# A change to a kernel

A Trainium2 kernel in raw Bass. Each change is traced through the code before it is run; then its result is given, and at the end why.

## The inputs

The reference program's inputs, by name, type and shape:

~~~text
L0_attn_x: float32 [8, 1024, 256]
L0_attn_Wq: float32 [256, 128]
L0_attn_Wk: float32 [256, 128]
L0_attn_Wv: float32 [256, 256]
L0_attn_Wg: float32 [256, 256]
L0_attn_Wgk1: float32 [256, 16]
L0_attn_Wgk2: float32 [16, 128]
L0_attn_bgk2: float32 [128]
L0_attn_Wout: float32 [256, 256]
L0_attn_rms_w: float32 [64]
L0_ffn_ln1_w: float32 [256]
L0_ffn_ln2_w: float32 [256]
L0_ffn_wq: float32 [256, 256]
L0_ffn_wk: float32 [256, 256]
L0_ffn_wv: float32 [256, 256]
L0_ffn_wo: float32 [256, 256]
L0_ffn_gate_w: float32 [8, 256]
L0_ffn_w1: float32 [8, 512, 256]
L0_ffn_w2: float32 [8, 256, 512]
L0_ffn_w3: float32 [8, 512, 256]
~~~

## The kernel

This version passes the check below. Parts that the changes do not touch are left out, as marked.

~~~python
from contextlib import ExitStack
import concourse.bass as bass
from concourse import mybir
def stage_semaphore(nc, stage, name):
    sem = nc.alloc_semaphore(name)
    stage.semaphores.append(sem)
    return sem
class Stage(ExitStack):
    def __init__(self, nc):
        super().__init__()
        self.nc, self.semaphores = nc, []
    def __exit__(self, *error):
# ... lines 13 to 17 left out
def gla_and_projections(nc, ctx, x, Wq, Wk, Wv, Wg, Wgk1, Wgk2, bgk2, Wout, rms_w,
                        ln1_w, wq, wk, wv, x1y_d, qk_d, v_d, n_batches=8):
    P, D, T = 128, 256, 4
    HT = P * T
    C = 32
# ... lines 23 to 26 left out
    ALU, ACT, AX = mybir.AluOpType, mybir.ActivationFunctionType, mybir.AxisListType
    def sb(name, shape, dt=f32):
        return ctx.enter_context(nc.sbuf_tensor("a_" + name, shape, dt))
# ... lines 30 to 36 left out
    ident, ones = sb("ident", [P, P]), sb("ones", [P, P])
# ... lines 38 to 54 left out
    S = sb("S", [P, NC + 1, DV])
# ... lines 56 to 67 left out
    hi, lo = sb("hi", [P, 4, HT], f32r), sb("lo", [P, 4, HT], f32r)
# ... lines 69 to 72 left out
    names = ("w_in", "consts0", "consts", "filled", "wT_ps", "wT_done", "x_in0", "x_in1", "st_done", "mv_done", "rstd_done",
# ... lines 74 to 78 left out
             "qk2_ps", "hi_done", "lo_done", "v2_ps", "v_done", "rstd_eps", "rs_eps", "roots_eps", "stored", "store_free", "zero",
# ... lines 80 to 95 left out
    def _(sp):
# ... lines 97 to 109 left out
        def body(n, half, b, b_next, more, more2):
# ... lines 111 to 114 left out
            for which in (0, 1):
                sp.wait_ge(s["lo_done"], n * 4 + (3, 5)[which])
                for part, buf in ((0, hi), (1, lo)):
# ... lines 118 to 127 left out
    def _(act):
# ... lines 129 to 169 left out
        def body(n, half, b, b_next, more, more2):
# ... lines 171 to 188 left out
            for j in range(4):
                act.wait_ge(s["qk2_ps"], n * 4 + (j + 1))
                A.copy(hi[:, j], p_g[:, j]).then_inc(s["hi_done"], 1)
# ... lines 192 to 200 left out
    def _(dve):
        V_ = nc.vector
# ... lines 203 to 221 left out
        def normalise(f, r):
            dve.wait_ge(s["rstd_done"], f + 1)
            for t in range(T):
                last = V_.tensor_scalar(xn[:, t], xin[:, r, t], mv[:, t, 0:1], rstd[:, t:t + 1], ALU.subtract, ALU.mult)
# ... lines 226 to 230 left out
        def running_sums(f):
# ... lines 232 to 235 left out
            V_.tensor_scalar(zm[:], zm[:], 1.0 / 16.0, -3.0, ALU.mult, ALU.max).then_inc(s["g1"], 1)
            dve.wait_ge(s["g1"], f + 1)
            V_.tensor_tensor_scan(cum[:], keep[:], zm[:], 0.0, ALU.mult, ALU.add).then_inc(s["cum_done"], 1)
# ... lines 239 to 244 left out
        def decayed(f):
# ... lines 246 to 248 left out
            V_.tensor_tensor(kt[:], k_s[:], e_out[:], ALU.mult)
            last = V_.tensor_tensor(qt[:], q_s[:], e_in[:], ALU.mult)
# ... lines 251 to 256 left out
        def states(f, half, chunks):
            dve.wait_ge(s["inc_ps"], f + 1)
            for c in chunks:
# ... lines 260 to 266 left out
                V_.scalar_tensor_tensor(S[:, c + 1], S[:, c], decay[:, c:c + 1], p_f[:, c % 4, (c // 4) * DV:(c // 4 + 1) * DV],
                                        ALU.mult, ALU.add).then_inc(s["S_step"], 1)
# ... lines 269 to 274 left out
        for j in range(3):
            dve.wait_ge(s["wT_ps"], j + 1)
# ... lines 277 to 303 left out
        def body(n, half, b, b_next, more, more2):
# ... lines 305 to 308 left out
            V_.reduce_sum(ss[:], o2[:].rearrange("p t (h v) -> p (t h) v", h=H), AX.X).then_inc(s["ss_done"], 1)
# ... lines 310 to 314 left out
            V_.tensor_tensor(ov, ov, rs[:].rearrange("p (a o) -> p a o", o=1).to_broadcast([P, T * H, DV]), ALU.mult).then_inc(s["on_done"], 1)
            dve.wait_ge(s["on_done"], n1)
            V_.tensor_tensor(o_s[:], o_s[:], G[half][:], ALU.mult).then_inc(s["og_done"], 1)
# ... lines 318 to 335 left out
            for t in range(T):
                last = V_.tensor_scalar(xr[:, t], x1y[:, t, 0], mvb[:, t, 0:1], roots[:, 1, t:t + 1], ALU.subtract, ALU.mult)
# ... lines 338 to 340 left out
            for k in range(2):
                dve.wait_ge(s["xrT_done"], n * 2 + (k + 1))
                V_.scalar_tensor_tensor(xrTl[:, k], p_g[:, 2 + k], ln1w_s[:, k:k + 1], xrT[:, k].bitcast(f32), ALU.mult, ALU.subtract).then_inc(s["xrTl_done"], 1)
# ... lines 344 to 347 left out
            for j in (0, 1):
                dve.wait_ge(s["hi_done"], n * 4 + (j + 1))
                V_.tensor_tensor(lo[:, j], p_g[:, j], hi[:, j].bitcast(f32), ALU.subtract).then_inc(s["lo_done"], 1)
            if more2:
                normalise(n + 2, half)
            for j in (2, 3):
                dve.wait_ge(s["hi_done"], n * 4 + (j + 1))
                V_.tensor_tensor(lo[:, j], p_g[:, j], hi[:, j].bitcast(f32), ALU.subtract).then_inc(s["lo_done"], 1)
            for t in range(T):
                last = V_.tensor_scalar(x1y[:, t, 1], x1y[:, t, 0], mvb[:, t, 0:1], roots[:, 0, t:t + 1], ALU.subtract, ALU.mult)
# ... lines 358 to 362 left out
    def _(pool):
        g = nc.gpsimd
        g.memset(ident[:], 0.0)
# ... lines 366 to 368 left out
        g.affine_select(out=ident[:], in_=ident[:], compare_op=ALU.not_equal, fill=1.0, base=0, pattern=[[-1, P]], channel_multiplier=1)
        m4 = mask[:].rearrange("p (t c j) -> p t c j", c=4, j=C)
        g.affine_select(out=m4, in_=m4, compare_op=ALU.is_ge, fill=0.0, base=0, pattern=[[0, T], [-C, 4], [0, C]], channel_multiplier=1).then_inc(s["zero"], 1)
        pool.wait_ge(s["zero"], 2)
        g.affine_select(out=m4, in_=m4, compare_op=ALU.is_ge, fill=0.0, base=0, pattern=[[0, T], [C, 4], [1, C]], channel_multiplier=-1).then_inc(s["consts0"], 1)
# ... lines 374 to 383 left out
        def hats(f):
# ... lines 385 to 387 left out
            g.tensor_tensor(kh[:], k_s[:], e_tail[:], ALU.mult).then_inc(s["hats"], 1)
            pool.wait_ge(s["exps"], f + 1)
            g.tensor_tensor(qh[:], q_s[:], e_cum[:], ALU.mult).then_inc(s["hats"], 1)
# ... lines 391 to 393 left out
        def body(n, half, b, b_next, more, more2):
# ... lines 395 to 400 left out
            g.tensor_scalar(roots[:, 1], mvb[:, :, 1], 1.0 + EPS, EPS * EPS, ALU.mult, ALU.add).then_inc(s["roots_eps"], 1)
# ... lines 402 to 407 left out
    def _(pe):
        mm, tr = nc.tensor.matmul, nc.tensor.transpose
        pe.wait_ge(s["w_in"], 14 * 16)
        pe.wait_ge(s["consts"], 1)
        for j in range(3):
            for k in range(2):
                for m in range(2):
                    last = tr(p_g[:, j, k * D + m * P:k * D + (m + 1) * P], w_raw[:, j, m, k * P:(k + 1) * P], ident[:])
            last.then_inc(s["wT_ps"], 1)
        pe.wait_ge(s["wT_done"], 3)
        for k in range(2):
            last = tr(p_g[0:16, 3, k * P:(k + 1) * P], Wgk1_s[:, k, :], ident[:])
        last.then_inc(s["gk_ps"], 1)
        pe.wait_ge(s["gk1T_done"], 1)
        for k in range(2):
            last = mm(p_g[:, 3, k * P:(k + 1) * P], Wgk1T[:, k * P:(k + 1) * P], Wgk2_s[:], start=True, stop=True)
        last.then_inc(s["gk_ps"], 1)
        pe.wait_ge(s["front_done"], 1)
        def product(out, wide, x, w, low_ready=None):
            terms = [(0, 0, 0), (0, 0, 1), (0, 1, 0), (0, 1, 1), (1, 0, 0), (1, 0, 1)]
            for i, (px, pw, k) in enumerate(terms):
# ... lines 429 to 431 left out
                last = mm(out, a, b, start=(i == 0), stop=(i == 5))
            return last
        def transposes(dst, src, done, each=False):
            for k in range(2):
                for t in range(T):
                    last = tr(dst[:, k, t * P:(t + 1) * P], src[:, t, k * P:(k + 1) * P], ident[:])
# ... lines 438 to 452 left out
        def key_transposes(f):
            pe.wait_ge(s["vg_taken"], f * T + 1)
            pe.wait_ge(s["hats"], f * 2 + 1)
            for t in range(T):
                last = tr(p_f[:, 3, t * P:(t + 1) * P], kh[:, t * P:(t + 1) * P], ident[:])
            last.then_inc(s["khT_ps"], 1)
        def chunks(f):
# ... lines 460 to 462 left out
            for t in range(T):
                at = slice(t * P, (t + 1) * P)
                for h in range(H):
                    rows = slice(h * DK, (h + 1) * DK)
                    last = mm(p_f[:, h, at], kt[rows, at], qt[rows, at], start=True, stop=True)
                    if t == T - 1:
                        last.then_inc(s["AT_ps"], 1)
            for c in range(4):
                pe.wait_ge(s["AT_done"], f * T + (c + 1))
                pe.sem_inc(s["pe_turn"], 1)
                for t in range(T):
                    for h in range(H):
                        rows = slice(c * C, (c + 1) * C)
                        last = mm(p_f[h * DK:(h + 1) * DK, c, t * DV:(t + 1) * DV], khat[rows, t, h * DK:(h + 1) * DK],
# ... lines 477 to 482 left out
        def body(n, half, b, b_next, more, more2):
# ... lines 484 to 489 left out
            for t in range(T):
                bank, at = t // 2, (t % 2) * D
                for c in range(4):
                    mm(p_g[c * C:(c + 1) * C, bank, at:at + D], qh[:, t * P + c * C:t * P + (c + 1) * C], Sbd[:, t * 4 + c, :],
                       start=True, stop=False, skip_group_check=True)
                for h in range(H):
                    last = mm(p_g[:, bank, at + h * DV:at + (h + 1) * DV], AT[:, h, t * P:(t + 1) * P], V[:, t, h * DV:(h + 1) * DV],
                              start=False, stop=True, skip_group_check=True)
# ... lines 498 to 504 left out
            for t in range(T):
                bank, at = t // 2, (t % 2) * D
                for k in range(2):
                    last = mm(p_g[:, bank, at:at + D], ogT[:, k, t * P:(t + 1) * P], Wout_s[:, k, :], start=(k == 0), stop=(k == 1))
# ... lines 509 to 527 left out
def softmax_attention(nc, ctx, qk_d, v_d, o_d, rd_d, x1y_d, wo, gate_w, ln2_w, ahead, n_batches=8):
    P, N, KT = 128, 1024, 8
    R = 64
    RING = 4
# ... lines 532 to 537 left out
    ALU, ACT, AX = mybir.AluOpType, mybir.ActivationFunctionType, mybir.AxisListType
    SCALE = 0.25
    def sb(name, shape, dt=f32):
        return ctx.enter_context(nc.sbuf_tensor("b_" + name, shape, dt))
    def sem(name):
        return stage_semaphore(nc, ctx, "b_" + name)
    qst = [sb(f"qst{r}", [P, N], f32r) for r in range(RING)]
    kst = [sb(f"kst{r}", [P, N], f32r) for r in range(RING)]
    vst = [sb(f"vst{r}", [P, KT, 2, 32]) for r in range(RING)]
    ones, zrow = sb("ones", [2, N]), sb("zrow", [2, N])
    ident = sb("ident", [P, P])
# ... lines 549 to 560 left out
    names = ("q_zero", "k_zero", "ident0", "id", *(f"rows{r}" for r in range(RING)), "m_ps", "m_red", "hi_done", "hl_done", "mT_ps",
             "e_ps", "e_done", "pv_done", "oT_done", "o_stored", "o_free", "o_last", "ahead_w", "ahead_o", "ahead_id0", "ahead_id", "ahead_n", "ahead_k", "ahead_f", "den_in", "den_rec", "den_hi", "den_done", "den_out",
             *(f"q_in{r}" for r in range(RING)), *(f"m_in{r}" for r in range(RING)), "start")
# ... lines 564 to 577 left out
    def pairs(eng, body):
        for pair in range(PAIRS):
            body(pair, pair // RING, pair % RING, pair < PAIRS - 1, pair < PAIRS - 2, pair < PAIRS - 3)
    block = ctx.enter_context(nc.Block())
    @block.sync
    def _(sp):
# ... lines 584 to 599 left out
        for r in range(RING):
# ... lines 601 to 622 left out
        def body(pair, i, r, more1, more, more3):
            if more3:
                sp.wait_ge(s["pv_done"], pair * KT + 2)
                load(pair + 3, (r + 3) % RING)
            if more1:
                maxima((r + 1) % 2, (r + 1) % RING, pair * SLOTS + (NEG_AT + 4))
# ... lines 629 to 672 left out
    def _(pool):
        g = nc.gpsimd
        for r in range(RING):
            g.memset(qst[r][:].bitcast(f32), 0.0).then_inc(s["q_zero"], 1)
        g.memset(ident[:], 0.0).then_inc(s["ident0"], 1)
        pool.wait_ge(s["ident0"], 1)
        g.affine_select(out=ident[:], in_=ident[:], compare_op=ALU.not_equal, fill=1.0, base=0, pattern=[[-1, P]], channel_multiplier=1).then_inc(s["id"], 1)
        g.memset(ahead.ident[:], 0.0).then_inc(s["ahead_id0"], 1)
        g.iota(head_i[:], [[1, 16], [0, 16]], base=0, channel_multiplier=-1).then_inc(s["ahead_n"], 1)
        pool.wait_ge(s["ahead_id0"], 1)
        g.affine_select(out=ahead.ident[:], in_=ahead.ident[:], compare_op=ALU.not_equal, fill=1.0, base=0, pattern=[[-1, P]], channel_multiplier=1).then_inc(s["ahead_id"], 1)
        pool.wait_ge(s["ahead_id"], 1)
        def split(pair, half):
# ... lines 686 to 688 left out
            g.tensor_copy(hl[:, :, 0], mxq[half][:]).then_inc(s["hi_done"], 1)
            pool.wait_ge(s["hi_done"], pair + 1)
# ... lines 691 to 704 left out
    def _(dve):
        V_ = nc.vector
        V_.memset(ones[:], 1.0)
        V_.memset(zrow[:], 0.0)
        for r in range(RING):
            V_.memset(kst[r][:].bitcast(f32), 0.0).then_inc(s["k_zero"], 1)
        V_.memset(vst[RING - 1][:], 1.0)
# ... lines 712 to 724 left out
        def reduce(pair, half, j):
# ... lines 726 to 729 left out
            V_.reduce_max(mxq[half][:, h, qt:qt + 1], p_m[j % 2][:], AX.X).then_inc(s["m_red"], 1)
# ... lines 731 to 741 left out
    def _(pe):
        mm, tr = nc.tensor.matmul, nc.tensor.transpose
        pe.wait_ge(s["id"], 1)
        pe.wait_ge(s["start"], 1)
        def max_half(pair, r, half):
# ... lines 747 to 750 left out
            mm(p_m[j % 2][:, kh * 512:(kh + 1) * 512], qst[r][rows(h), qt * P:(qt + 1) * P], kst[r][rows(h), kh * 512:(kh + 1) * 512], start=True, stop=True).then_inc(s["m_ps"], 1)
        def max_transpose(pair, bank):
            pe.wait_ge(s["hl_done"], pair + 2)
            tr(p_e[bank][0:32, 0:P], hl[:].rearrange("p h k c -> p (h k c)").bitcast(f32), ident[:]).then_inc(s["mT_ps"], 1)
        def loaded(r, i):
            pe.wait_ge(s[f"q_in{r}"], i * (16 * LOADS) + 16 * LOADS)
        def values(step, part):
# ... lines 758 to 763 left out
            for h in range(2):
                for a in range(2):
                    last = mm(p_o[32 * (2 * h + a):32 * (2 * h + a) + 32, at:at + 256], vst[step // KT % RING][:, step % KT, h, :],
                              probs[(2 * step + h) % BUFS][:, a * 512 + at:a * 512 + at + 256], start=(step % KT == 0 and part == 0), stop=(step % KT == KT - 1), skip_group_check=True)
            if part == 1:
                last.then_inc(s["pv_done"], 1)
        def max_next(half):
            pair, r = half // 32, half // 32 % RING
            if half % 32 == 0:
                loaded(r, pair // RING)
                if pair < RING:
# ... lines 775 to 780 left out
        for part in range(2):
            for g in range(4):
                mm(p_o[32 * g:32 * g + 32, part * 256:part * 256 + 256], vst[RING - 1][:, 0, 0, :], probs[BUFS - 2][:, 0:256], start=(part == 0), stop=False, skip_group_check=True)
        def body(pair, i, r, more1, more, more3):
            pe.wait_ge(s[f"m_in{r}"], i * 32 + 32)
            def scores(e):
                kt, h, a, u = e // 4, e % 4 // 2, e % 2, slot(e) if more1 else e
                pe.wait_ge(s["e_done"], pair * SLOTS + (u + 1))
                mm(p_e[u % EB][:], kst[r][rows(h), kt * P:(kt + 1) * P], qst[r][rows(h), a * 512:(a + 1) * 512], start=True, stop=True).then_inc(s["e_ps"], 1)
# ... lines 790 to 815 left out
class ProjectionTiles:
    def __init__(self, nc, ctx, ident):
        P, D, HT = 128, 256, 512
        f32, f32r = mybir.dt.float32, mybir.dt.float32r
        def sb(name, shape, dt=f32):
            return ctx.enter_context(nc.sbuf_tensor("c_" + name, shape, dt))
        self.wo_raw, self.gw_raw, self.ln2 = sb("wo_raw", [P, 2, D]), sb("gw_raw", [8, D]), sb("ln2", [P, 2])
        self.ident, self.heads = ident, sb("heads", [32, 2, P], f32r)
# ... lines 824 to 831 left out
def output_projection_and_gate(nc, ctx, ahead, o_d, rd_d, x1y_d, out_d, xg_d, ones_r, lower_r, slots, counts, w1, w3, w2, raw, n_batches=8):
    P, D, T, NE = 128, 256, 4, 8
    HT = P * T
    EPS = 1e-5
    f32, f32r = mybir.dt.float32, mybir.dt.float32r
    ALU, ACT, AX = mybir.AluOpType, mybir.ActivationFunctionType, mybir.AxisListType
    def sb(name, shape, dt=f32):
        return ctx.enter_context(nc.sbuf_tensor("c_" + name, shape, dt))
    wo_raw, gw_raw, ln2, ident, heads, oin, rd, xy = ahead.wo_raw, ahead.gw_raw, ahead.ln2, ahead.ident, ahead.heads, ahead.oin, ahead.rd, ahead.xy
# ... lines 841 to 849 left out
    NT = 2 * n_batches * T
    REGION = NT * P
    C = 2 * T
    i32 = mybir.dt.int32
    whole, lower = sb("whole", [P, P]), sb("lower", [P, P])
    expert_i, expert = sb("expert_i", [P, NE], i32), sb("expert", [P, NE])
    within = sb("within", [P, NE, C + 1])
    chosen = sb("chosen", [P, T, 2])
    hot, cum = [sb(f"hot{r}", [P, NE, C + 1], f32r) for r in range(2)], [sb(f"cum{r}", [P, NE, C + 1], f32r) for r in range(2)]
# ... lines 859 to 863 left out
    names = ("lower_done", "iota_done", "start_done", "raw_in", "chosen_done", "hot_done", "cum_done", "slot_ps", "where_done", "slot_done", "wT_ps", "wT_done", "in0", "in1", "sums_in", "sums_rec", "sums_hi", "sums_done", "sums_out", "rd_ps",  "oin0", "oin1", "rd0", "rd1", "in_free", "oT_done", "h_ps", "h_done", "ms_done", "ms_eps",
# ... lines 865 to 875 left out
    def _(sp):
# ... lines 877 to 895 left out
        for j, src in enumerate((w1[0].rearrange("(a p) d -> p a d", p=P), w3[0].rearrange("(a p) d -> p a d", p=P), w2[0].rearrange("(a p) i -> p a i", p=P))):
            sp.dma_start(raw[j][:].rearrange("p (a d) -> p a d", a=src.shape[1]), src).then_inc(s["raw_in"], 16)
        sp.wait_ge(s["raw_in"], 48)
    @block.gpsimd
    def _(pool):
# ... lines 901 to 904 left out
        g.iota(expert_i[:], [[1, NE]], base=0, channel_multiplier=0).then_inc(s["iota_done"], 1)
# ... lines 906 to 957 left out
    def _(dve):
        V_ = nc.vector
        for n, c in (("in_free", 2), ("ms_done", 1)):
            dve.sem_inc(s[n], c)
        def normalised(n, half, b, before):
# ... lines 963 to 967 left out
            V_.tensor_tensor(oT[half][:], oin[half][:], p1[:], ALU.mult).then_inc(s["oT_done"], 1)
        V_.memset(whole[:], 1.0)
        normalised(0, 0, 0, False)
        dve.wait_ge(s["wT_ps"], 1)
# ... lines 972 to 995 left out
        def count(n):
# ... lines 997 to 1002 left out
            V_.tensor_tensor(hot[r][:, :, 1:], chosen[:].rearrange("p t (k o) -> p o (t k)", o=1).to_broadcast([P, NE, C]),
                             expert[:].rearrange("p (e o) -> p e o", o=1).to_broadcast([P, NE, C]), ALU.is_equal).then_inc(s["hot_done"], 1)
            dve.wait_ge(s["hot_done"], 2 * n + 2)
            V_.tensor_tensor_scan(cum[r][:].rearrange("p e c -> p (e c)"), within[:].rearrange("p e c -> p (e c)"), hot[r][:].bitcast(f32).rearrange("p e c -> p (e c)"), 0.0, ALU.mult, ALU.add).then_inc(s["cum_done"], 1)
            dve.wait_ge(s["cum_done"], n + 1)
            if n + 1 < N:
                V_.tensor_copy(hot[1 - r][:, :, 0], cum[r][:, :, C].bitcast(f32)).then_inc(s["hot_done"], 1)
            else:
                V_.tensor_copy(counts[:], cum[r][:, :, C].bitcast(f32)).then_inc(s["hot_done"], 1)
        def place(n):
            r = n % 2
            dve.wait_ge(s["slot_ps"], n + 1)
            V_.tensor_tensor(where[:], p5[:], hot[r][:, :, 1:].bitcast(f32), ALU.mult).then_inc(s["where_done"], 1)
            dve.wait_ge(s["where_done"], n + 1)
            V_.reduce_sum(slots[:, n * C:(n + 1) * C], where[:].rearrange("p e c -> p c e"), AX.X).then_inc(s["slot_done"], 1)
        def shares(n):
# ... lines 1019 to 1023 left out
            V_.tensor_tensor(xg[n % 3][:, :, D + 1], ed[:], xg[n % 3][:, :, D], ALU.mult).then_inc(s["share_done"], 1)
        dve.wait_ge(s["lower_done"], 1)
        V_.tensor_copy(ones_r[:], whole[:])
# ... lines 1027 to 1029 left out
        V_.tensor_scalar(hot[0][:, :, 0], expert[:], float(REGION // P), None, ALU.mult).then_inc(s["start_done"], 1)
        dve.sem_inc(s["hot_done"], 1)
        def body(n, half, b, b_next, before, after):
# ... lines 1033 to 1058 left out
            for t in range(T):
                i = V_.tensor_scalar(xg[n % 3][:, t, 0:D], h[:, t], r_s[:, t:t + 1], None, ALU.mult)
            i.then_inc(s["xg_done"], 1)
        halves(dve, body)
        place(N - 2)
        choose(N - 1)
        count(N - 1)
        place(N - 1)
        shares(N - 1)
    @block.tensor
    def _(pe):
        mm, tr = nc.tensor.matmul, nc.tensor.transpose
        def spread(n, half, b):
            if b > 0:
                pe.wait_ge(s[f"rd{half}"], b * 32)
            if n > 0:
                pe.wait_ge(s["oT_done"], n)
            for k in range(2):
                i = mm(p1[:, k, :], heads[:, k], rd[half][:], start=True, stop=True)
            i.then_inc(s["rd_ps"], 1)
        spread(0, 0, 0)
        for k in range(2):
            for m in range(2):
                tr(p2[:, 0, k * D + m * P:k * D + (m + 1) * P], wo_raw[:, m, k * P:(k + 1) * P], ident[:])
            i = tr(p2[:, 1, k * NE:(k + 1) * NE], gw_raw[:, k * P:(k + 1) * P], ident[0:NE, 0:NE])
        i.then_inc(s["wT_ps"], 1)
        spread(1, 1, 0)
        pe.wait_ge(s["wT_done"], 1)
        def router_transposes(n, half):
            pe.wait_ge(s["xg_done"], n + 1)
            for t in range(T):
                for k in range(2):
                    i = tr(p3[:, k, t * P:(t + 1) * P], xg[n % 3][:, t, k * P:(k + 1) * P], ident[:])
            i.then_inc(s["xgT_ps"], 1)
        def router(n):
            pe.wait_ge(s["xgT_done"], n + 1)
            for t in range(T):
                for k in range(2):
                    i = mm(p4[:, t, :], xgT[:, k, t * P:(t + 1) * P], gwT[:, k, :], start=(k == 0), stop=(k == 1))
            i.then_inc(s["lg_ps"], 1)
        def places(n):
            r = n % 2
            pe.wait_ge(s["cum_done"], n + 1)
            if n > 0:
                pe.wait_ge(s["where_done"], n)
            mm(p5[:], ones_r[:], cum[r][:, :, 0:C], start=True, stop=False)
            mm(p5[:], lower_r[:], hot[r][:, :, 1:], start=False, stop=True).then_inc(s["slot_ps"], 1)
        def body(n, half, b, b_next, before, after):
            n1 = n + 1
            pe.wait_ge(s["oT_done"], n1)
            for t in range(T):
                if before and t % 2 == 0:
                    pe.wait_ge(s["h_done"], 2 * n - 1 + t // 2)
                for k in range(2):
                    i = mm(p2[:, t // 2, (t % 2) * D:(t % 2 + 1) * D], oT[half][:, k, t * P:(t + 1) * P], woT[:, k, :], start=(k == 0), stop=(k == 1))
            i.then_inc(s["h_ps"], 1)
            if before:
                router_transposes(n - 1, 1 - half)
            if n + 2 < N:
                spread(n + 2, half, b + 1)
            if before:
                router(n - 1)
            if n > 1:
                places(n - 2)
        halves(pe, body)
        router_transposes(N - 1, 1)
        places(N - 2)
        router(N - 1)
        places(N - 1)
def invert_places_and_transpose_weights(nc, ctx, ident, ones_r, lower_r, slots, counts, raw, token_of, pick, expert_of, w1, w3, w2, up_hi, up_lo, w2T, NT, TILES):
    P, D, I, NE = 128, 256, 512, 8
    C2 = 2 * NT
    REGION = NT * P
    f32, i32 = mybir.dt.float32, mybir.dt.int32
    ALU, AX = mybir.AluOpType, mybir.AxisListType
    def sb(name, shape, dt=f32):
        return ctx.enter_context(nc.sbuf_tensor("r_" + name, shape, dt))
# ... lines 1136 to 1142 stand in the diff
    past, ex = sb("past", [P, TILES], mybir.dt.bfloat16), sb("ex", [P, TILES])
    ones_b = sb("ones_b", [NE, P], mybir.dt.bfloat16)
    is_pad = [sb(f"is_pad{r}", [P, 2, P], mybir.dt.bfloat16) for r in range(2)]
# ... lines 1146 to 1164 stand in the diff
    def _(sp):
        for e in range(1, NE):
            for j, src in enumerate((w1[e].rearrange("(a p) d -> p a d", p=P), w3[e].rearrange("(a p) d -> p a d", p=P), w2[e].rearrange("(a p) i -> p a i", p=P))):
                sp.wait_ge(s[f"wT_ps{2 * j + 1}"], e)
                sp.dma_start(raw[j][:].rearrange("p (a d) -> p a d", a=src.shape[1]), src).then_inc(s[f"raw_in{j}"], 16)
    @block.scalar
    def _(act):
        for e in range(NE):
            for j in range(6):
                act.wait_ge(s[f"wT_ps{j}"], e + 1)
                if j < 4:
                    nc.scalar.copy(up_hi[:, e, j // 2, j % 2], p_w[j][:]).then_inc(s[f"hi_done{j}"], 1)
                else:
                    nc.scalar.copy(w2T[:, e, 2 * j - 8:2 * j - 6].rearrange("p a n -> p (a n)"), p_w[j][:]).then_inc(s[f"free{j}"], 1)
            for j in range(4):
                act.wait_ge(s[f"rest_ps{j}"], e + 1)
                nc.scalar.copy(up_lo[:, e, j // 2, j % 2], p_w[j][:]).then_inc(s[f"free{j}"], 1)
    @block.gpsimd
    def _(pool):
        g = nc.gpsimd
        g.iota(base_i[:], [[REGION, NE]], base=0, channel_multiplier=0)
        g.iota(iota_i[:], [[1, WIDE]], base=0, channel_multiplier=0)
        g.iota(lanes_i[:], [[0, TILES]], base=0, channel_multiplier=1)
        g.iota(early_i[:], [[P, 2]], base=0, channel_multiplier=1)
        g.iota(val_i[:], [[2 * P, NT], [1, 2]], base=1, channel_multiplier=2).then_inc(s["iotas"], 1)
    @block.vector
    def _(dve):
        V_ = nc.vector
        done = [0]
        def then(ins):
            done[0] += 1
            ins.then_inc(s["dve"], 1)
            dve.wait_ge(s["dve"], done[0])
        V_.memset(ones[:], 1.0).then_inc(s["ones_done"], 1)
        V_.memset(ones_b[:], 1.0)
        V_.memset(first_i[:, 0:1], 1)
        V_.memset(expert_of[:, 0:1], 0)
        V_.tensor_scalar(less[:], ident[:], -1.0, None, ALU.mult).then_inc(s["less_done"], 1)
        then(V_.tensor_copy(slot_i[:], slots[:]))
        V_.tensor_scalar(of_i[:], slot_i[:], REGION.bit_length() - 1, None, ALU.arith_shift_right)
        V_.tensor_scalar(lo_i[:], slot_i[:], P - 1, None, ALU.bitwise_and)
        then(V_.tensor_scalar(hi_i[:], slot_i[:], REGION - 1, None, ALU.bitwise_and))
        V_.tensor_copy(of[:], of_i[:])
        V_.tensor_copy(lo[:], lo_i[:])
        then(V_.tensor_scalar(hi_i[:], hi_i[:], 7, None, ALU.arith_shift_right))
        dve.wait_ge(s["iotas"], 1)
        V_.tensor_copy(hi[:], hi_i[:])
        V_.tensor_copy(base[:], base_i[:])
        V_.tensor_copy(iota[:], iota_i[:])
        V_.tensor_copy(early[:], early_i[:])
        then(V_.tensor_copy(val[:], val_i[:]))
        dve.wait_ge(s["n_ps"], 1)
        then(V_.tensor_tensor(total[:], p_n, base[:], ALU.subtract))
        then(V_.tensor_scalar(full[:], total[:], float(P - 1), None, ALU.add))
        then(V_.tensor_copy(full_i[:], full[:]))
        then(V_.tensor_scalar(full_i[:], full_i[:], 7, None, ALU.arith_shift_right))
        then(V_.tensor_copy(tiles[:], full_i[:]))
        then(V_.tensor_tensor_scan(end[:], ones[:, 0:NE], tiles[:], 0.0, ALU.mult, ALU.add))
        then(V_.tensor_tensor(begin[:], end[:], tiles[:], ALU.subtract))
        then(V_.tensor_tensor(first[:], of[:].rearrange("p (c o) -> p c o", o=1).to_broadcast([P, C2, NE]), iota[:, 0:NE].rearrange("p (o e) -> p o e", o=1).to_broadcast([P, C2, NE]), ALU.is_equal))
        then(V_.tensor_tensor(first[:], first[:], begin[:].rearrange("p (o e) -> p o e", o=1).to_broadcast([P, C2, NE]), ALU.mult))
        then(V_.reduce_sum(first_sum[:], first[:], AX.X))
        then(V_.tensor_tensor(hi[:], hi[:], first_sum[:], ALU.add))
        then(V_.tensor_tensor(which[:], of[:, 0:4].rearrange("p (c o) -> p c o", o=1).to_broadcast([P, 4, NE]), iota[:, 0:NE].rearrange("p (o e) -> p o e", o=1).to_broadcast([P, 4, NE]), ALU.is_equal))
# ... lines 1229 to 1234 stand in the diff
                dve.wait_ge(s["inv_ps"], c - RING + 1)
            V_.tensor_scalar(is_lo[r][:], iota[:, 0:P], lo[:, c:c + 1], None, ALU.is_equal)
# ... lines 1237 to 1252 stand in the diff
            V_.tensor_tensor(first_i[:, 1:TILES], ex[:, 1:TILES], ex[:, 0:TILES - 1], ALU.not_equal)
        def pads(e):
            r = e % 2
            if e > 1:
                dve.wait_ge(s["pad_ps"], e - 1)
            V_.tensor_scalar(is_first[r][:], iota[:, 0:TILES], lone[:, e:e + 1], None, ALU.is_equal)
            for j in range(2):
                last = V_.tensor_scalar(is_pad[r][:, j], iota[:, 0:P], rank[:, j, e:e + 1], early[:, j:j + 1], ALU.is_equal, ALU.mult)
            last.then_inc(s["pads"], 1)
        per = C2 // NE
# ... lines 1263 to 1269 stand in the diff
            if e == NE - 1:
                pads(e)
            for i in range(per):
                column(e * per + i)
        dve.wait_ge(s["pad_ps"], NE)
        V_.tensor_copy(pad_i[:], p_pad)
        dve.wait_ge(s["inv_ps"], C2)
        V_.tensor_scalar(valid[:], p_inv[:], 0.0, None, ALU.is_gt)
        V_.tensor_scalar(empty_i[:], p_inv[:], 0.0, None, ALU.is_equal)
        then(V_.tensor_scalar(inv_i[:], p_inv[:], -1.0, 0.0, ALU.add, ALU.max))
        V_.tensor_scalar(choice_i[:], inv_i[:], 1, None, ALU.bitwise_and)
        then(V_.tensor_scalar(token_of[:], inv_i[:], 1, None, ALU.arith_shift_right))
        then(V_.tensor_copy(before_i[:, 1:TILES], token_of[:, 0:TILES - 1]))
        then(V_.copy_predicated(before_i[:], first_i[:], pad_i[:]))
        then(V_.copy_predicated(before_i[:], none_i[:], lanes_i[:]))
        V_.copy_predicated(token_of[:], empty_i[:], before_i[:])
        then(V_.tensor_tensor(pick[:, :, 1], choice_i[:], valid[:], ALU.mult))
        then(V_.tensor_tensor(pick[:, :, 0], valid[:], pick[:, :, 1], ALU.subtract))
    @block.tensor
    def _(pe):
        mm, tr = nc.tensor.matmul, nc.tensor.transpose
        pe.wait_ge(s["ones_done"], 1)
        mm(p_n, ones[:], counts[:], start=True, stop=True).then_inc(s["n_ps"], 1)
        def column(c):
            pe.wait_ge(s["hot"], c + 1)
            mm(p_inv[:], is_lo[c % RING][:], is_hi[c % RING][:], start=(c == 0), stop=(c == C2 - 1), skip_group_check=True).then_inc(s["inv_ps"], 1)
        def transposes(e, j):
            if e > 0:
                pe.wait_ge(s[f"raw_in{j}"], e * 16)
            for half in range(2):
                b = 2 * j + half
                if e > 0:
                    pe.wait_ge(s[f"free{b}"], e)
                for i in range(4):
                    if j < 2:
                        src = raw[j][:].rearrange("p (a d) -> p a d", a=4)[:, i, half * P:(half + 1) * P]
                    else:
                        src = raw[j][:].rearrange("p (a i) -> p a i", a=2)[:, i % 2, (2 * half + i // 2) * P:(2 * half + i // 2 + 1) * P]
                    if j < 2:
                        last = mm(p_w[b][:, i * P:(i + 1) * P], src, ident[:], start=(i == 0), stop=False, is_transpose=True, skip_group_check=True)
                    else:
                        last = tr(p_w[b][:, i * P:(i + 1) * P], src, ident[:])
                last.then_inc(s[f"wT_ps{b}"], 1)
        def rest(e, b):
            pe.wait_ge(s[f"hi_done{b}"], e + 1)
            mm(p_w[b][:], less[:], up_hi[:, e, b // 2, b % 2], start=False, stop=True, skip_group_check=True).then_inc(s[f"rest_ps{b}"], 1)
        def pads(e):
            pe.wait_ge(s["pads"], e + 1)
            for j in range(2):
                last = mm(p_pad, is_pad[e % 2][:, j], is_first[e % 2][:], start=(e == 0 and j == 0), stop=(e == NE - 1 and j == 1), skip_group_check=True)
            last.then_inc(s["pad_ps"], 1)
        per = C2 // NE
        pe.wait_ge(s["less_done"], 1)
        for e in range(NE):
            for j in range(3):
                transposes(e, j)
            for b in range(4):
                rest(e, b)
# ... lines 1328 to 1335 stand in the diff
                pads(e - 1)
            if e == NE - 1:
                pads(e)
            for i in range(per):
                column(e * per + i)
def experts(nc, ctx, ident, xg_d, up_hi, up_lo, w2T, ln2_w, token_of, pick, expert_of, out_d, TILES):
    P, D, I, NE = 128, 256, 512, 8
    f32, f32r, i32 = mybir.dt.float32, mybir.dt.float32r, mybir.dt.int32
    ALU, ACT = mybir.AluOpType, mybir.ActivationFunctionType
    def sb(name, shape, dt=f32):
        return ctx.enter_context(nc.sbuf_tensor("d_" + name, shape, dt))
    ln2 = sb("ln2", [P, 2])
    tok, to = [sb(f"tok{r}", [P, 1], i32) for r in range(4)], [sb(f"to{r}", [P, 1], i32) for r in range(2)]
    xs = [sb(f"xs{r}", [P, D + 2]) for r in range(4)]
    part, share = [sb(f"part{r}", [P, 2]) for r in range(4)], [sb(f"share{r}", [P, 1]) for r in range(4)]
    xh, xl = [sb(f"xh{r}", [P, 2, P], f32r) for r in range(2)], [sb(f"xl{r}", [P, 2, P], f32r) for r in range(2)]
    act_s, h = [sb(f"act{r}", [P, I]) for r in range(2)], [sb(f"h{r}", [P, I]) for r in range(2)]
    hT = [sb(f"hT{r}", [P, 4, P]) for r in range(2)]
    y = [sb(f"y{r}", [P, D]) for r in range(2)]
    p_x = ctx.enter_context(nc.psum_tensor("d_p_x", [P, 4, P], f32))
    p_up = [ctx.enter_context(nc.psum_tensor(f"d_p_up{r}", [P, 2, I], f32)) for r in range(2)]
    p_h = ctx.enter_context(nc.psum_tensor("d_p_h", [P, 4, P], f32))
    p_y = ctx.enter_context(nc.psum_tensor("d_p_y", [P, 512], f32))
    names = ("tok_done", "turn", "part_done", "share_done", *(f"x_in{r}" for r in range(4)), "xT_ps", "xh_done", "xT_done",
             "ln_in", "up_ps", "act_done", "h_done", "hT_ps", "hT_done", "y_ps", "y_done", "to_done", "y_out0", "y_out1", "y_free", "start")
    s = {n: stage_semaphore(nc, ctx, "d_" + n) for n in names}
    block = ctx.enter_context(nc.Block())
    @block.sync
    def _(sp):
        with nc.allow_non_contiguous_dma("256 weights, once"):
            sp.dma_start(ln2[:], ln2_w.rearrange("(k p) -> p k", p=P)).then_inc(s["ln_in"], 16)
    @block.gpsimd
    def _(pool):
        g = nc.gpsimd
        def gather(m, r):
            g.tensor_copy(tok[r][:], token_of[:, bass.ds(m, 1)]).then_inc(s["tok_done"], 1)
            pool.wait_ge(s["tok_done"], m - 2)
            pool.sem_inc(s["turn"], 1)
            g.indirect_dma_start(xs[r][:], None, xg_d, bass.IndirectOffsetOnAxis(ap=tok[r][:, 0:1], axis=0)).then_inc(s[f"x_in{r}"], 16)
        def scatter(m, q, i, previous):
            r = q % 2
            g.tensor_copy(to[r][:], token_of[:, bass.ds(m, 1)]).then_inc(s["to_done"], 1)
            pool.wait_ge(s["to_done"], m + 1)
            if previous:
                pool.wait_ge(s[f"y_out{1 - r}"], i * 32 + (0, 16, 16, 32)[q])
                pool.sem_inc(s["y_free"], 1)
            pool.wait_ge(s["y_done"], m + 3)
            pool.sem_inc(s["turn"], 1)
            g.indirect_dma_start(out_d, bass.IndirectOffsetOnAxis(ap=to[r][:, 0:1], axis=0), y[r][:], None, compute_op=ALU.add).then_inc(s[f"y_out{r}"], 16)
        for m in range(3):
            g.indirect_dma_start(xs[m][:], None, xg_d, bass.IndirectOffsetOnAxis(ap=token_of[:, m:m + 1], axis=0)).then_inc(s[f"x_in{m}"], 16)
        def round(i, first, last):
            for q in range(4):
                m = i * 4 + q
                if not last or q == 0:
                    if not first or q > 0:
                        pool.wait_ge(s["xT_ps"], m)
                        pool.wait_ge(s["share_done"], m)
                    gather(m + 3, (q + 3) % 4)
                scatter(m, q, i, not first or q > 0)
        round(0, True, False)
        with pool.Fori(1, TILES // 4 - 1) as i:
            round(i, False, False)
        round(TILES // 4 - 1, False, True)
        pool.wait_ge(s["y_out1"], 16 * TILES // 2)
    @block.scalar
    def _(act):
        def transposed(m, r):
            act.wait_ge(s["hT_ps"], m + 1)
            nc.scalar.copy(hT[1 - r][:], p_h[:]).then_inc(s["hT_done"], 1)
        with act.Fori(0, TILES // 2) as i:
            for r in (0, 1):
                m = i * 2 + r
                act.wait_ge(s["up_ps"], 2 * m + 1)
                nc.scalar.activation(act_s[r][:], p_up[r][:, 0], ACT.Silu).then_inc(s["act_done"], 1)
                transposed(m, r)
        transposed(TILES, 0)
    @block.vector
    def _(dve):
        V_ = nc.vector
# ... lines 1416 to 1420 left out
        def scaled(m, r):
            dve.wait_ge(s["xT_ps"], m + 1)
            for k in range(2):
                last = V_.tensor_scalar(xh[r][:, k], p_x[:, k], ln2[:, k:k + 1], None, ALU.mult)
            last.then_inc(s["xh_done"], 1)
            dve.wait_ge(s["xh_done"], m + 1)
            for k in range(2):
                last = V_.scalar_tensor_tensor(xl[r][:, k], p_x[:, k], ln2[:, k:k + 1], xh[r][:, k].bitcast(f32), ALU.mult, ALU.subtract)
            last.then_inc(s["xT_done"], 1)
        def shared(m, q):
            V_.tensor_tensor(part[q][:], xs[q][:, D:D + 2], pick[:, bass.ds(m, 1), :].rearrange("p o k -> p (o k)"), ALU.mult).then_inc(s["part_done"], 1)
            dve.wait_ge(s["part_done"], m + 1)
            V_.tensor_tensor(share[q][:], part[q][:, 0:1], part[q][:, 1:2], ALU.add).then_inc(s["share_done"], 1)
        def evacuate(m, q):
# ... lines 1435 to 1437 left out
            V_.tensor_scalar(y[1 - r][:], p_y[:, 0:D], share[(q + 3) % 4][:, 0:1], None, ALU.mult).then_inc(s["y_done"], 1)
        scaled(0, 0)
        shared(0, 0)
        def tile(m, q, more):
# ... lines 1442 to 1448 left out
            V_.tensor_tensor(h[r][:], act_s[r][:], p_up[r][:, 1], ALU.mult).then_inc(s["h_done"], 1)
            evacuate(m, q)
        with dve.Fori(0, TILES // 4 - 1) as i:
            for q in range(4):
                tile(i * 4 + q, q, True)
        for q in range(4):
            tile(TILES - 4 + q, q, q < 3)
        evacuate(TILES, 0)
    @block.tensor
    def _(pe):
        mm, tr = nc.tensor.matmul, nc.tensor.transpose
# ... lines 1460 to 1462 left out
        def input_transposes(q, count):
            pe.wait_ge(s[f"x_in{q}"], count)
            for k in range(2):
                last = tr(p_x[:, k, :], xs[q][:, k * P:(k + 1) * P], ident[:])
            last.then_inc(s["xT_ps"], 1)
        def up(m, r, u, e):
            parts = [(xh, up_hi, 0), (xh, up_lo, 0), (xl, up_hi, 0), (xh, up_hi, 1), (xh, up_lo, 1), (xl, up_hi, 1)]
            for j, (x, w, k) in enumerate(parts):
                last = mm(p_up[r][:, u], x[r][:, k], w[:, bass.ds(e, 1), u, k, :].rearrange("p o n -> p (o n)"), start=(j == 0), stop=(j == 5))
            last.then_inc(s["up_ps"], 1)
        def inner_transposes(m, r):
            pe.wait_ge(s["h_done"], m + 1)
            for k in range(4):
                last = tr(p_h[:, k, :], h[r][:, k * P:(k + 1) * P], ident[:])
            last.then_inc(s["hT_ps"], 1)
        def down(m, r, e):
            pe.wait_ge(s["hT_done"], m + 1)
            pe.wait_ge(s["y_done"], m + 1)
            for k in range(4):
                last = mm(p_y[:, 0:D], hT[r][:, k], w2T[:, bass.ds(e, 1), k, :].rearrange("p o n -> p (o n)"), start=(k == 0), stop=(k == 3))
# ... lines 1483 to 1496 left out
        with pe.Fori(0, TILES // 4 - 1) as i:
            round(i, False)
        round(TILES // 4 - 1, True)
        inner_transposes(TILES, 1)
        down(TILES, 1, expert(TILES - 1))
def layer_kernel(nc, x, Wq, Wk, Wv, Wg, Wgk1, Wgk2, bgk2, Wout, rms_w, ln1_w, ln2_w, wq, wk, wv, wo, gate_w, w1, w2, w3, out):
    B, N, D = x.shape
    P = 128
    NT = B * N // P
    NE = gate_w.shape[0]
    TILES = 2 * NT + NE
    f32, i32 = mybir.dt.float32, mybir.dt.int32
# ... lines 1509 to 1516 left out
    with ExitStack() as ctx:
        def sb(name, shape, dt=f32):
            return ctx.enter_context(nc.sbuf_tensor(name, shape, dt))
        counts, ident = sb("counts", [P, NE]), sb("ident", [P, P])
        ones_r, lower_r = sb("ones_r", [P, P], mybir.dt.float32r), sb("lower_r", [P, P], mybir.dt.float32r)
        token_of, pick = sb("token_of", [P, TILES], i32), sb("pick", [P, TILES, 2])
        expert_of = sb("expert_of", [1, TILES + 1], i32)
# ... lines 1524 to 1528 left out
        with ExitStack() as tiles:
            ahead = ProjectionTiles(nc, tiles, ident)
            with Stage(nc) as stage:
                softmax_attention(nc, stage, qk_d, v_d, o_d, rd_d, x1y_d, wo, gate_w, ln2_w, ahead, B)
            with Stage(nc) as stage:
                output_projection_and_gate(nc, stage, ahead, o_d, rd_d, x1y_d, out_d, xg_d, ones_r, lower_r, slots, counts, w1, w3, w2, raw, B)
        with ExitStack() as weights:
# ... lines 1536 to 1538 left out
            with Stage(nc) as stage:
                invert_places_and_transpose_weights(nc, stage, ident, ones_r, lower_r, slots, counts, raw, token_of, pick, expert_of, w1, w3, w2, up_hi, up_lo, w2T, NT, TILES)
            with Stage(nc) as stage:
                experts(nc, stage, ident, xg_d, up_hi, up_lo, w2T, ln2_w, token_of, pick, expert_of, out_d, TILES)
# ... lines 1543 to 1564 left out
~~~

## The check

Each version is built for the chip and then run in the instruction-level simulator with its race detector on. The run must end, and the outputs must be finite and agree with the reference within bounds. A version can fail by a data race, a semaphore race, a deadlock, NaN or inf, wrong values, a read of memory that it has not written, or a refusal by the build. The simulator fills memory that was never written with NaN and refuses most reads of bytes that still belong to an earlier tile.

## Change 1, to the kernel above

~~~diff
--- before.py
+++ after.py
@@ -1136,7 +1136,11 @@
     ones = sb("ones", [P, P])
     less = sb("less", [P, P], mybir.dt.float32r)
     WIDE = max(P, TILES)
-    iota_i, iota = sb("iota_i", [P, WIDE], i32), sb("iota", [P, WIDE])
+    RING = 16
+    lo_tiles, hi_tiles = sb("lo_tiles", [P, RING, P]), sb("hi_tiles", [P, RING, WIDE])
+    is_lo, is_hi = [lo_tiles[:, r] for r in range(RING)], [hi_tiles[:, r, 0:TILES] for r in range(RING)]
+    spare = [hi_tiles[:, r].bitcast(i32) for r in range(8, 14)]
+    iota_i, iota = spare[0], sb("iota", [P, WIDE])
     lanes_i, early_i, early = sb("lanes_i", [P, TILES], i32), sb("early_i", [P, 2], i32), sb("early", [P, 2])
     which, chose, other, rank = sb("which", [P, 4, NE]), sb("chose", [P, 2, NE]), sb("other", [P, 2, NE], mybir.dt.float32r), sb("rank", [P, 2, NE])
     lone, own, end_of = sb("lone", [P, NE]), sb("own", [P, NE]), sb("end_of", [P, 1])
@@ -1146,19 +1150,17 @@
     is_first = [sb(f"is_first{r}", [P, TILES], mybir.dt.bfloat16) for r in range(2)]
     first_i, none_i, pad_i = sb("first_i", [P, TILES], i32), sb("none_i", [P, TILES], i32), sb("pad_i", [P, TILES], i32)
     valid, empty_i, inv_i, choice_i, before_i = sb("valid", [P, TILES]), sb("empty_i", [P, TILES], i32), sb("inv_i", [P, TILES], i32), sb("choice_i", [P, TILES], i32), sb("before_i", [P, TILES], i32)
-    val_i, val = sb("val_i", [P, C2], i32), sb("val", [P, C2])
+    val_i, val = spare[1][:, 0:C2], sb("val", [P, C2])
     base_i, base = sb("base_i", [P, NE], i32), sb("base", [P, NE])
     total, full, full_i, tiles, end, begin = sb("total", [P, NE]), sb("full", [P, NE]), sb("full_i", [P, NE], i32), sb("tiles", [P, NE]), sb("end", [P, NE]), sb("begin", [P, NE])
-    slot_i, of_i, of, hi_i, lo_i, hi, lo = sb("slot_i", [P, C2], i32), sb("of_i", [P, C2], i32), sb("of", [P, C2]), sb("hi_i", [P, C2], i32), sb("lo_i", [P, C2], i32), sb("hi", [P, C2]), sb("lo", [P, C2])
-    first, first_sum = sb("first", [P, C2, NE]), sb("first_sum", [P, C2])
-    RING = 4
-    is_lo = [sb(f"is_lo{r}", [P, P]) for r in range(RING)]
-    is_hi = [sb(f"is_hi{r}", [P, TILES]) for r in range(RING)]
+    slot_i, of_i, hi_i, lo_i = (spare[r][:, 0:C2] for r in range(2, 6))
+    of, hi, lo = sb("of", [P, C2]), sb("hi", [P, C2]), sb("lo", [P, C2])
+    first, first_sum = lo_tiles[:, 8:16].rearrange("p r (c e) -> p (r c) e", e=NE), sb("first_sum", [P, C2])
     p_s = ctx.enter_context(nc.psum_tensor("r_p_s", [P, 512], f32))
     p_n, p_rank, p_ex, p_pad = p_s[:, 0:NE], p_s[:, 16:32].rearrange("p (j e) -> p j e", j=2), p_s[:, 32:32 + TILES], p_s[:, 256:256 + TILES]
     p_inv = ctx.enter_context(nc.psum_tensor("r_p_inv", [P, TILES], f32))
     p_w = [ctx.enter_context(nc.psum_tensor(f"r_p_w{r}", [P, 512], f32)) for r in range(6)]
-    names = ("iotas", "other_done", "rank_ps", "past_done", "ex_ps", "pads", "pad_ps", "ones_done", "n_ps", "dve", "hot", "inv_ps", *(f"raw_in{j}" for j in range(3)), *(f"wT_ps{j}" for j in range(6)), *(f"hi_done{j}" for j in range(4)), *(f"rest_ps{j}" for j in range(4)), *(f"free{j}" for j in range(6)), "less_done")
+    names = ("iotas", "other_done", "past_done", "ex_ps", "pads", "pad_ps", "ones_done", "n_ps", "dve", "hot", "inv_ps", *(f"raw_in{j}" for j in range(3)), *(f"wT_ps{j}" for j in range(6)), *(f"hi_done{j}" for j in range(4)), *(f"rest_ps{j}" for j in range(4)), *(f"free{j}" for j in range(6)), "less_done")
     s = {n: stage_semaphore(nc, ctx, "r_" + n) for n in names}
     block = ctx.enter_context(nc.Block())
     @block.sync
@@ -1229,6 +1231,9 @@
         two = which[:].rearrange("p (t k) e -> p t k e", k=2)
         then(V_.tensor_tensor(chose[:], two[:, :, 0], two[:, :, 1], ALU.add))
         V_.tensor_scalar(other[:], chose[:], -1.0, 1.0, ALU.mult, ALU.add).then_inc(s["other_done"], 1)
+        then(V_.tensor_tensor(own[:], end[:], ident[:, 0:NE], ALU.mult))
+        then(V_.reduce_sum(end_of[:], own[:], AX.X))
+        V_.tensor_scalar(past[:], iota[:, 0:TILES], end_of[:, 0:1], None, ALU.is_ge).then_inc(s["past_done"], 1)
         def column(c):
             r = c % RING
             if c >= RING:
@@ -1237,16 +1242,12 @@
             V_.tensor_scalar(is_hi[r][:], iota[:, 0:TILES], hi[:, c:c + 1], val[:, c:c + 1], ALU.is_equal, ALU.mult).then_inc(s["hot"], 1)
         def ranks():
             dve.wait_ge(s["other_done"], 1)
-            dve.wait_ge(s["rank_ps"], 1)
+            dve.wait_ge(s["ex_ps"], 1)
             then(V_.scalar_tensor_tensor(rank[:], p_rank, 1.0, other[:].bitcast(f32), ALU.add, ALU.mult))
             then(V_.tensor_scalar(rank[:], rank[:], -1.0, None, ALU.add))
             then(V_.tensor_scalar(lone[:], tiles[:], 0.0, 4.0 * TILES, ALU.is_equal, ALU.mult))
             then(V_.tensor_tensor(lone[:], lone[:], begin[:], ALU.add))
-            then(V_.tensor_tensor(own[:], end[:], ident[:, 0:NE], ALU.mult))
-            then(V_.reduce_sum(end_of[:], own[:], AX.X))
-            V_.tensor_scalar(past[:], iota[:, 0:TILES], end_of[:, 0:1], None, ALU.is_ge).then_inc(s["past_done"], 1)
         def experts_of_tiles():
-            dve.wait_ge(s["ex_ps"], 1)
             then(V_.tensor_copy(ex[:], p_ex))
             V_.tensor_scalar(expert_of[:, 1:TILES + 1], ex[0:1, :], float(NE - 1), None, ALU.min)
             V_.tensor_scalar(none_i[:], ex[:], float(NE), None, ALU.is_ge)
@@ -1263,7 +1264,6 @@
         for e in range(NE):
             if e == 1:
                 ranks()
-            if e == 2:
                 experts_of_tiles()
             if e > 0:
                 pads(e - 1)
@@ -1328,8 +1328,7 @@
             if e == 0:
                 pe.wait_ge(s["other_done"], 1)
                 mm(p_rank, lower_r[:], other[:], start=True, stop=False, skip_group_check=True)
-                mm(p_rank[:, 1], ones_r[:], other[:, 0], start=False, stop=True, skip_group_check=True).then_inc(s["rank_ps"], 1)
-            if e == 1:
+                mm(p_rank[:, 1], ones_r[:], other[:, 0], start=False, stop=True, skip_group_check=True)
                 pe.wait_ge(s["past_done"], 1)
                 mm(p_ex, ones_b[:], past[0:NE, :], start=True, stop=True).then_inc(s["ex_ps"], 1)
             if e > 0:
~~~

### Trace

1. Hunks, all in `invert_places_and_transpose_weights`.
- Hunk 1: `RING` goes from 4 to 16. `is_lo` and `is_hi` become views of `lo_tiles` [P,16,P] and `hi_tiles` [P,16,WIDE]. `spare` is rows 8 to 13 of `hi_tiles` as i32, and `iota_i` is row 8.
- Hunk 2: `val_i` is row 9; `slot_i`, `of_i`, `hi_i`, `lo_i` are rows 10 to 13. `first` is rows 8 to 15 of `lo_tiles`. Semaphore `rank_ps` is removed.
- Hunk 3: the writes of `own`, `end_of`, `past` move to just after `other`.
- Hunk 4: `ranks` waits on `ex_ps` instead of `rank_ps`; `experts_of_tiles` loses its `ex_ps` wait.
- Hunk 5: `experts_of_tiles` runs at e == 1, directly after `ranks`.
- Hunk 6: the `p_ex` matmul moves to e == 0, after the `p_rank` matmuls, which no longer increment.

2. Sizes. With 8 batches of 1024 tokens, NT = 64, C2 = 128, TILES = 136, WIDE = 136, per = 16. `first` is 8 rows × (128/8 = 16) = 128 by 8, equal to [P, C2, NE]. The slices `0:C2` fit in 136. The views keep dim 0 as partitions, and row offsets of 544 and 512 bytes are multiples of 4. An i32 view of an f32 tile keeps the element size.

3. Space per partition. Added: 16×512 = 8192 and 16×544 = 8704, together 16896 bytes. Removed: 2048 + 2176 (old rings), 4096 (`first`), 544 (`iota_i`), 5×512 = 2560, together 11424. Growth is 5472 bytes. The allocations of `up_hi`, `up_lo`, `w2T`, `raw` and `slots` are left out, so the total cannot be formed.

4. Are the aliased rows of `hi_tiles` dead before `column` overwrites them? The first overwrite is `is_hi[8]` at c = 8. Pool writes rows 8 and 9 by `iota`; the Vector engine passes `dve.wait_ge(s["iotas"], 1)`, copies `iota[:]` from `iota_i[:]`, and ends with `then(V_.tensor_copy(val[:], val_i[:]))`, which waits for its own completion. Rows 10 to 13 are last read at `V_.tensor_copy(hi[:], hi_i[:])`, ahead of that same `then`. The Trainium skill, "PSUM — Partial Sum Buffer", states that the Vector queue is strict FIFO and that an increment attached to an engine instruction fires on its completion. Many further `then` waits stand before c = 8. Pool's rows 8 and 9 and the Vector engine's rows 10 to 13 are disjoint, so the early `slot_i` write meets no `iota`. Nothing reads these integer tiles later: `pads` and `column` use `iota`, `hi`, `lo`, `val`, which remain separate tiles.

5. `first` against `is_lo[8..15]`. The last read is `then(V_.reduce_sum(first_sum[:], first[:], AX.X))`, complete before any `column`. The matmul reads `is_lo[r]` (128 columns) and `is_hi[r]` (136 columns), both fully rewritten as f32 in `column(c)` before `hot` reaches c+1, so no old integer bits are consumed.

6. Ring waits. c = 0 to 15 write slots 0 to 15 with no wait. c = 16 writes slot 0 after `inv_ps` ≥ 1, the matmul of column 0. c = 64 writes slot 0 after `inv_ps` ≥ 49, column 48, the previous user of slot 0. c = 127 writes slot 15 after `inv_ps` ≥ 112, column 111. Each wait names the slot's last reader; `hot` and `inv_ps` keep one incrementing engine each.

7. Moved block. `own` reads `end` (written under `then`) and `ident`, filled in an earlier stage. `past` reads `iota` and `end_of`, the latter after its `then`. `own` follows the write of `other` without a wait but touches none of its bytes. The `p_ex` matmul reads `ones_b`, set at the top of the Vector stream and covered by `past_done`.

8. Can the waits form a cycle? `past_done` now depends only on `n_ps` and `iotas`. PE at e = 0 runs transposes, `rest`, `p_rank`, `p_ex`, then columns 0 to 15, which the Vector engine supplies without waiting on PE. At e = 1 the Vector engine waits `ex_ps` ≥ 1, raised before those columns. `pads(e)` waits `pad_ps` ≥ e−1; PE's `pads(e−2)` needs `pads` ≥ e−1 and columns up to round e−2, all issued earlier. Every wait is reachable.

9. Reads of bank `p_s` by `ranks` and `experts_of_tiles`. `ex_ps` is attached to the `p_ex` matmul. The Trainium skill, "TensorE: Matmul & The Clock Gate", states that matmuls start and end in program order, so `ex_ps` ≥ 1 also covers both `p_rank` matmuls. `experts_of_tiles` is called only after `ranks`, so the dropped wait has been passed already.

10. Does PE write the bank while the Vector engine reads it? `p_n` is read under `then` before `other_done` rises, and PE waits on that before `p_rank`. After `p_ex`, PE's next write to `p_s` is `p_pad` in `pads(0)`, behind `pe.wait_ge(s["pads"], 1)`. The Vector engine raises `pads` to 1 in its `pads(0)`, after the `p_rank` read and `then(V_.tensor_copy(ex[:], p_ex))` have both completed. The next read of the bank is `pad_i` from `p_pad`, after `pad_ps` ≥ 8. The bank alternates cleanly.

11. Written-bits. `p_ex` with `start=True` clears the bank's bits, now before `p_rank` is read. The same PSUM page states that bits are cleared, not data, so columns 16 to 31 keep the finished sums; both `p_rank` matmuls precede the clear. `p_pad` starts its group at e = 0, j = 0, after `p_ex`, and no other `start=True` hits this bank until its sixteenth matmul. The sums are unchanged.

12. Same-engine neighbours after the reorder. `pads(0)` reads `lone` and `rank`, both finished under `then` in `ranks`. The last three instructions of `experts_of_tiles` read `ex` after its `then`; their outputs `none_i` and `first_i` are read at the end, behind later `then` waits. The removed tail of `ranks` took two `then` waits with it, which guarded only `own` and `end_of` and moved along with them. The `done` counter is built in trace order, so it stays consistent. No use of `s["rank_ps"]` remains: the wait and the increment are both in the diff.

13. Weighing. No printed line shows a race, a cycle or a changed value. The riskiest new access is the Vector write of `is_hi[8]` and `is_hi[9]` over Pool's `iota` output, closed by `dve.wait_ge(s["iotas"], 1)` and `then(V_.tensor_copy(val[:], val_i[:]))`. Next comes the `p_rank` read, closed by `dve.wait_ge(s["ex_ps"], 1)`. The open point is 5472 more bytes in a stage holding all expert weights, whose total cannot be formed; a refusal by the build is the likeliest way to fail. The forecast is a pass.

Verdict before the run: it passes the check (chance of passing: 82 in 100).

### Result

The version passed the check. It also gave the right result on a Trainium2 chip.

## Why change 1 passed

A near version failed with a data race:

~~~text
PsumBankConflict: PSUM bank conflict (core 0): DVE READ(r_p_s) and the earlier PE WRITE(r_p_s) both use PSUM bank 0, partitions 0-31, and nothing orders them: the earlier instruction is PE instruction #12628 and engine DVE is only synchronized with PE instructions through #12626.
Prior Instruction I-26981 :  PE Matmult out=[dt.float32@r_p_s_set+256:[[512, 128], [1, 136]]] in=[dt.bfloat16@r_is_first0_set:[[136, 128], [1, 136]], dt.bfloat16@r_is_pad0_set+128:[[256, 128], [1, 128]]] start_tensor_calc=False stop_tensor_calc=False tile_size=(128, 128) tile_position=(0, 0)  update:S[r_pad_ps]++1
[cut]
~~~

From that version to this one (the hunks that bear on the fault; one other is left out):

~~~diff
--- before.py
+++ after.py
@@ -1232,4 +1232,7 @@
         then(V_.tensor_tensor(chose[:], two[:, :, 0], two[:, :, 1], ALU.add))
         V_.tensor_scalar(other[:], chose[:], -1.0, 1.0, ALU.mult, ALU.add).then_inc(s["other_done"], 1)
+        then(V_.tensor_tensor(own[:], end[:], ident[:, 0:NE], ALU.mult))
+        then(V_.reduce_sum(end_of[:], own[:], AX.X))
+        V_.tensor_scalar(past[:], iota[:, 0:TILES], end_of[:, 0:1], None, ALU.is_ge).then_inc(s["past_done"], 1)
         def column(c):
             r = c % RING
@@ -1240,14 +1243,10 @@
         def ranks():
             dve.wait_ge(s["other_done"], 1)
-            dve.wait_ge(s["rank_ps"], 1)
+            dve.wait_ge(s["ex_ps"], 1)
             then(V_.scalar_tensor_tensor(rank[:], p_rank, 1.0, other[:].bitcast(f32), ALU.add, ALU.mult))
             then(V_.tensor_scalar(rank[:], rank[:], -1.0, None, ALU.add))
             then(V_.tensor_scalar(lone[:], tiles[:], 0.0, 4.0 * TILES, ALU.is_equal, ALU.mult))
             then(V_.tensor_tensor(lone[:], lone[:], begin[:], ALU.add))
-            then(V_.tensor_tensor(own[:], end[:], ident[:, 0:NE], ALU.mult))
-            then(V_.reduce_sum(end_of[:], own[:], AX.X))
-            V_.tensor_scalar(past[:], iota[:, 0:TILES], end_of[:, 0:1], None, ALU.is_ge).then_inc(s["past_done"], 1)
         def experts_of_tiles():
-            dve.wait_ge(s["ex_ps"], 1)
             then(V_.tensor_copy(ex[:], p_ex))
             V_.tensor_scalar(expert_of[:, 1:TILES + 1], ex[0:1, :], float(NE - 1), None, ALU.min)
@@ -1266,5 +1265,4 @@
             if e == 1:
                 ranks()
-            if e == 2:
                 experts_of_tiles()
             if e > 0:
@@ -1331,6 +1329,5 @@
                 pe.wait_ge(s["other_done"], 1)
                 mm(p_rank, lower_r[:], other[:], start=True, stop=False, skip_group_check=True)
-                mm(p_rank[:, 1], ones_r[:], other[:, 0], start=False, stop=True, skip_group_check=True).then_inc(s["rank_ps"], 1)
-            if e == 1:
+                mm(p_rank[:, 1], ones_r[:], other[:, 0], start=False, stop=True, skip_group_check=True)
                 pe.wait_ge(s["past_done"], 1)
                 mm(p_ex, ones_b[:], past[0:NE, :], start=True, stop=True).then_inc(s["ex_ps"], 1)
~~~

The weak place is the bank of `p_s`: `p_ex` (columns 32 to 167) and `p_pad` (256 to 391) share it. The Trainium skill, "PSUM — Partial Sum Buffer", states that two engines on one bank and quadrant collide even at disjoint columns.

In the near version `experts_of_tiles()` ran at `e == 2`, after the Vector `pads(0)` had raised `pads` and released PE's `p_pad` matmuls. The message names the second of them, `I-26981`, #12628, with DVE synchronized only through #12626. That is two instructions earlier, likely the `p_ex` matmul that raises `ex_ps`. The read is not named in the message, but the code leaves only `V_.tensor_copy(ex[:], p_ex)`: `p_n` and `p_rank` are read before `pads` reaches 1, and `p_pad` is read after `pad_ps` reaches 8.

The original kernel has the same lines, protected by the ring wait `dve.wait_ge(s["inv_ps"], c - RING + 1)`. With `RING = 4`, column 31 waits for 28, the matmul of column 27, issued after PE's `pads(0)`. With `RING = 16` it waits for 16, column 15, issued before it.

This version computes `past` early, issues the `p_ex` matmul at `e == 0`, and calls `experts_of_tiles()` at `e == 1`, behind `dve.wait_ge(s["ex_ps"], 1)` in `ranks`. `then(V_.tensor_copy(ex[:], p_ex))` completes before `pads` reaches 1, and `pe.wait_ge(s["pads"], e + 1)` holds the `p_pad` writes until then.

The trace in hindsight. Step 10 decided it: it placed the `p_rank` and `p_ex` reads before the first increment of `pads`, which PE's `p_pad` writes wait on. Step 13 ranked the aliased `is_hi[8]` write as riskiest, while the near version's run shows the exposed place was the bank of `p_s`. Step 6 checked the ring waits for slot reuse alone and missed that the wait at `RING = 4` had also ordered the `p_ex` read. Step 2 took 8 batches; the 136 in the message agrees. Step 3 left the space total open on left-out lines; the build accepting the kernel settles that the 5472 added bytes fit.

To carry over. When a ring is deepened, recompute what its slot-reuse wait reaches on the other engine and list the accesses it had ordered by the way. Each Vector read of a PSUM bank and quadrant that matmuls also write, at any columns, needs a wait or an all-engine barrier that places it before or after those matmuls.
